# A change to a kernel

A Trainium2 kernel in Tile for eight cores. Each change is traced through the code before it is run; then its result is given, and at the end why.

## The inputs

From the reference program:

~~~python
kernel_name = 'mk_seq_postln_d1_jaxref_r4_233e1b'
_drawn_inputs = setup_float32
def setup_float32(seed: int=0):
    np.random.seed(seed)
    _w = jnp.asarray
    def _L0_attn_setup():
        import jax, jax.numpy as jnp
        import numpy as np
        D_MODEL = 512
        HEADS = 16
        HEAD_DIM = D_MODEL // HEADS
        key = jax.random.key(0)
        k1, k2, k3 = jax.random.split(key, 3)
        B, S = (1, 512)
        x = jax.random.normal(k1, (B, S, D_MODEL), dtype=jnp.float32)
        Wqkv_w = jax.random.normal(k2, (D_MODEL + 2 * HEAD_DIM, D_MODEL), dtype=jnp.float32) * D_MODEL ** (-0.5)
        Wqkv_b = jnp.zeros((D_MODEL + 2 * HEAD_DIM,), dtype=jnp.float32)
        out_w = jax.random.normal(k3, (D_MODEL, D_MODEL), dtype=jnp.float32) * D_MODEL ** (-0.5)
        out_b = jnp.zeros((D_MODEL,), dtype=jnp.float32)
        return {'x': x, 'Wqkv_w': Wqkv_w, 'Wqkv_b': Wqkv_b, 'out_w': out_w, 'out_b': out_b}
    _L0_attn_in = _L0_attn_setup()
    def _L0_ffn_setup():
        import jax, jax.numpy as jnp
        import numpy as np
        B, S, D, E, FF, TOPK = (4, 512, 512, 8, 128, 2)
        key = jax.random.key(0)
        k0, k1, k2, k3, k4 = jax.random.split(key, 5)
        x = jax.random.normal(k0, (B, S, D), dtype=jnp.float32)
        router_w = jax.random.normal(k1, (E, D), dtype=jnp.float32) * 0.02
        w1 = jax.random.normal(k2, (E, D, FF), dtype=jnp.float32) * 0.02
        w2 = jax.random.normal(k3, (E, FF, D), dtype=jnp.float32) * 0.02
        w3 = jax.random.normal(k4, (E, D, FF), dtype=jnp.float32) * 0.02
        return {'x': x, 'router_w': router_w, 'w1': w1, 'w2': w2, 'w3': w3}
    _L0_ffn_in = _L0_ffn_setup()
    _d = {'L0_attn_x': _L0_attn_in['x'], 'L0_attn_Wqkv_w': _L0_attn_in['Wqkv_w'], 'L0_attn_Wqkv_b': _L0_attn_in['Wqkv_b'], 'L0_attn_out_w': _L0_attn_in['out_w'], 'L0_attn_out_b': _L0_attn_in['out_b'], 'L0_ffn_router_w': _L0_ffn_in['router_w'], 'L0_ffn_w1': _L0_ffn_in['w1'], 'L0_ffn_w2': _L0_ffn_in['w2'], 'L0_ffn_w3': _L0_ffn_in['w3']}
    _x0 = _d['L0_attn_x']
    _d['L0_attn_x'] = jax.random.normal(jax.random.fold_in(jax.random.key(0), 1), (2, 2048, 512), dtype=_x0.dtype)
    del _x0
    return _d
def setup_float32(seed=0):
    import zlib
    import numpy as np
    out = dict(_drawn_inputs(seed))
    spreads = {'L0_attn_Wqkv_b': (0.0, 0.1), 'L0_attn_out_b': (0.0, 0.1)}
    factors = {'L0_ffn_router_w': 3.723, 'L0_ffn_w1': 3.29, 'L0_ffn_w2': 3.215, 'L0_ffn_w3': 3.214}
    for name, (base, spread) in spreads.items():
        noise = np.random.default_rng([zlib.crc32(name.encode()), seed]).standard_normal(out[name].shape)
        drawn = base * np.exp(spread * noise) if base else spread * noise
        out[name] = jnp.asarray(drawn.astype(out[name].dtype))
    for name, factor in factors.items():
        out[name] = (out[name] * factor).astype(out[name].dtype)
    return out
def setup_inputs():
    return {k: jnp.asarray(v).astype(jnp.bfloat16) for k, v in setup_float32(0).items()}
~~~

## The kernel

This version passes the check below. Parts that the changes do not touch are left out, as marked.

~~~python
from collections import deque
import numpy as np
import ml_dtypes
import concourse.bass as bass
import concourse.tile as tile
from concourse import mybir
from concourse.libnrt import PhysicalAddress, get_dma_mask_from_physical, logical_to_physical_core_id
F32 = mybir.dt.float32
F16 = mybir.dt.float16
BF = mybir.dt.bfloat16
ACTF = mybir.ActivationFunctionType
OP = mybir.AluOpType
SHIFT = 50.0
# ... lines 14 to 17 left out
WARM = 1.3
ET = mybir.EngineType
# ... lines 20 to 38 left out
def kernel(tc, ins, outs):
# ... lines 40 to 51 left out
    iota_dram = nc.inline_tensor(np.tile(np.arange(8, dtype=np.float32), (128, 1)), name="iota8")
    with (
# ... lines 54 to 68 stand in the diff
        goods = const([128, 8, 64], BF, "goods")
        unsafe = const([1, 1], mybir.dt.int32, "unsafe")
        recv = [const([128, 8, 512], BF, f"recv{s}") for s in range(4)]
        with tc.collective(
            replica_groups=[list(range(8))],
            shared_outs=[kvall[:], goods[:], slow_dram[:, :, :]] + [r[:] for r in recv],
            sems=7,
        ) as cc:
            pid_sp = nc.sync.partition_id()
            pid_v = nc.vector.partition_id()
            c_sp = nc.sync.snap(pid_sp % 4)
# ... lines 80 to 86 stand in the diff
            bq = const([128, 4], BF, "bq")
            mask = const([128, 32], BF, "mask")
            obb = const([128, 512], BF, "obb")
            own = const([128, 4, 512], BF, "own")
            rwn = const([8, 512], BF, "rwn")
            iota8 = const([128, 8], F32, "iota8")
# ... lines 93 to 98 stand in the diff
            nc.scalar.dma_start(bkv[:], bqkv[512:576].unsqueeze(0).broadcast_to([128, 64]))
            wq_v = wqkv[0:512, :].rearrange("(g p) d -> p g d", p=128)
            with tc.manual_schedule(engines={ET.SP}):
                for j in (0, 2):
                    nc.sync.dma_start(xt[:, j:j + 2, :], xv[bass.ds(c_sp, 1), :, j:j + 2, :].rearrange("o p j d -> (o p) j d"))
                nc.sync.dma_start(wqn[:, 0:2], wq_v[:, 0:2])
                with nc.allow_non_contiguous_dma(reason="small bias"):
                    nc.sync.dma_start(bq[:], bqkv[0:512].rearrange("(g p) -> p g", p=128))
                nc.sync.dma_start(wqn[:, 2:4], wq_v[:, 2:4])
                nc.sync.dma_start(mask[:], mask_dram[bass.ds(c_sp, 1)].rearrange("o p q -> (o p) q"))
            warm = const([128, 256], BF, "warm")
# ... lines 110 to 117 left out
            Vx = const([128, 4, 4, 33], F16, "Vx")
            nc.gpsimd.memset(Vx[:], 1.0)
# ... lines 120 to 129 stand in the diff
                n = 512 if dt == F32 else 1024
                free.rotate(-1)
# ... lines 132 to 152 left out
            def mtile(dt=F32):
                return psM.tile([128, 512 if dt == F32 else 1024], dt, name="M", tag="M")[:]
            accb = psA.tile([128, 512], F32, name="accb")
            cols = [0.0]
            def mm(o, lhsT, rhs, **kw):
                cols[0] += int(np.prod(o.shape[1:])) * lhsT.shape[0] / 128
                nc.tensor.matmul(o, lhsT=lhsT, rhs=rhs, **kw)
            def tp(o, i, ident):
                cols[0] += int(np.prod(o.shape[1:]))
                nc.tensor.transpose(o, i, ident)
            def keep_warm(n, o=None):
                for _ in range(n):
                    mm(accb[:, 264:512] if o is None else o[:, 0:248], lhsT=warm[:, 0:128], rhs=warm[:, 0:248], start=o is not None, stop=True, skip_group_check=True)
            man = tc.manual_schedule(engines={ET.PE, ET.Activation, ET.DVE})
            man.__enter__()
            nc.vector.memset(warm[:], 0.25)
            own_slot = [None] + [nc.vector.snap((pid_v // 4) * 4 + (pid_v + dl) % 4) for dl in range(1, 4)]
            early = const([128, 1], BF, "early")
# ... lines 171 to 179 stand in the diff
            nc.vector.tensor_copy(wkvT[:].rearrange("p k e -> p (k e)"), ps[:, 0:256])
            keep_warm(4)
            def halves(dst, src, g):
                if g % 2 == 0:
                    nc.scalar.copy(dst, src)
                else:
                    nc.vector.tensor_copy(dst, src)
# ... lines 187 to 199 left out
            for j in range(4):
                for k in range(4):
                    mm(pskv[:, j * 64:(j + 1) * 64], lhsT=xT[:, k, j * 128:(j + 1) * 128], rhs=wkvT[:, k, :],
                       start=(k == 0), stop=(k == 3), skip_group_check=True)
            nc.vector.tensor_tensor(
                kvn[:].rearrange("p (j e) -> p j e", j=4), pskv[:, 0:256].rearrange("p (j e) -> p j e", j=4),
                bkv[:].unsqueeze(1).broadcast_to([128, 4, 64]), op=OP.add)
            with tc.high_priority():
                cc.remote_dma_broadcast_einops(kvall[:], kvn[:], remote_sem=cc.sems[0], repeat="R p f -> S p R f")
            cc.wait_inc(cc.sems[0], 16, acquire=[kvall[:]])
            KT = const([128, 4, 512], F16, "KT")
            KM = const([128, 16, 128], F16, "KM")
            QT = const([128, 4, 512], F16, "QT")
# ... lines 213 to 219 stand in the diff
                nc.gpsimd.tensor_copy(Vx[:, dl, :, 0:32], kvr[:, :, 32:64])
            def build_k(dl, pst):
                for j in range(4):
                    mm(pst[:, j * 128:(j + 1) * 128], lhsT=kr[:, dl, j].rearrange("p r e -> p (r e)"),
                       rhs=ident16[:], start=True, stop=True, skip_group_check=True)
                inst = nc.vector.tensor_copy(KT[:, dl, :], pst)
                km[dl] = nc.gpsimd.tensor_copy(KM[:, :, 32 * dl:32 * dl + 32], KT[:, dl, :].rearrange("p (b i) -> p b i", i=32))
                return inst
# ... lines 228 to 231 left out
            def q_proj(s, g0, g1, ps):
                for g in range(g0, g1):
                    for k in range(4):
                        mm(ps[:, g * 128:(g + 1) * 128], lhsT=wqT[:, k, g * 128:(g + 1) * 128], rhs=xT[:, k, 128 * s:128 * s + 128],
                           start=(k == 0), stop=(k == 3), skip_group_check=True)
                nc.vector.tensor_tensor(
                    QT[:, g0:g1, 128 * s:128 * s + 128], ps[:, g0 * 128:g1 * 128].rearrange("p (g t) -> p g t", t=128),
                    bqf[:, g0:g1].unsqueeze(2).broadcast_to([128, g1 - g0, 128]), op=OP.add)
# ... lines 240 to 244 left out
            def remote_kv():
# ... lines 246 to 248 left out
            xb = const([128, 4, 512], F32, "xb")
            xb16 = const([128, 512], F16, "xb16")
            def early_loads():
                with tc.manual_schedule(engines={ET.SP}):
# ... lines 253 to 255 left out
                    nc.sync.dma_start(obb[:], ob[0:512].unsqueeze(0).broadcast_to([128, 512]))
                    nc.sync.dma_start(iota8[:], iota_dram[:, :])
                    nc.sync.dma_start(w1s[:], w1[:, :, :].rearrange("e (p k) f -> p e k f", k=4))
            def late_loads():
                with tc.manual_schedule(engines={ET.SP}):
                    d = nc.sync.dma_start(w3s[:], w3[:, :, :].rearrange("e (p k) f -> p e k f", k=4))
                    tc.add_manual_dep(d.ins, arrived[0].ins.name, mybir.DependencyInfo(mybir.DependencyClass.Sync, mybir.DependencyReason.DATA), reason="after the K/V exchange")
                    nc.sync.dma_start(w2s[:], w2[:, :, :].rearrange("e p d -> p e d"))
            def build_vm(ps):
                for dl in range(4):
                    for m in range(4):
                        mm(ps[32 * dl:32 * dl + 32, 128 * m:128 * m + 128], lhsT=ident16[:, 32 * m:32 * m + 32], rhs=Vx[:, dl, :, 0:32],
                           start=True, stop=True, skip_group_check=True)
                nc.vector.tensor_copy(VM[:, :, 0:32].rearrange("p (j m) e -> p m j e", m=4), ps.rearrange("p (m j e) -> p m j e", m=4, j=4))
            owT = const([128, 4, 512], BF, "owT")
            rwT = const([128, 4, 8], BF, "rwT")
            def prep_ow(g):
                def f():
                    ps = ctile(BF)
                    for k in range(4):
                        tp(ps[:, k * 128:(k + 1) * 128], own[:, k, g * 128:(g + 1) * 128], identb[:])
                    with tc.high_priority():
                        nc.vector.tensor_copy(owT[:, g, :], ps[:, 0:512])
                return f
            def prep_rw():
                ps = ctile(BF)
                for k in range(4):
                    tp(ps[:, k * 8:(k + 1) * 8], rwn[:, bass.ds(k, 128, 4)], identb[0:8, 0:8])
                nc.vector.tensor_copy(rwT[:].rearrange("p k e -> p (k e)"), ps[:, 0:32])
            steps = []
            done = {}
            second = []
            now = [0]
            def add_bg(slot, new):
                for name, kind, deps, fn in new:
                    steps.append(((slot, name), kind, [((slot, d), g) for d, g in deps], fn, now[0]))
            def run_bg(kind):
                for st in sorted(steps, key=lambda st: st[0][1] != "oproj"):
                    name, k, deps, fn, born = st
                    if k in kind and now[0] > born and all(d in done and now[0] - done[d] >= g for d, g in deps):
                        steps.remove(st)
                        done[name] = now[0]
                        return fn() or (lambda: None)
                return None
            def ctile(dt=F32):
                t = sbank(dt)[:, 0]
# ... lines 302 to 309 stand in the diff
                nc.vector.tensor_scalar(rs[:], mv[:, 1:2], 1e-5, None, op0=OP.add)
                rs2 = wp.tile([128, 1], F32, name="rs2")
                nc.gpsimd.tensor_tensor(rs2[:], rs[:], mhalf[:], op=OP.pow)
                return rs2
            def normalize(dst, src, stats, then=None):
                mv = wp.tile([128, 2], F32, name="mv")
                nc.vector.bn_aggr(mv[:], stats[:])
                rs2 = rstd(mv)
                def scale():
                    nc.vector.tensor_scalar(dst, src, mv[:, 0:1], rs2[:], op0=OP.subtract, op1=OP.mult)
# ... lines 320 to 378 left out
            def down_mm(st, es, ps, hf, start):
                for e in es:
                    mm(ps, lhsT=st["h"][:, e, :], rhs=w2s[:, e, hf * 256:hf * 256 + 256], start=(start and e == es[0]), stop=True, skip_group_check=True)
            def half(hf):
                return slice(hf * 256, hf * 256 + 256)
            def post_steps(s, send=None):
                st = {}
                def s_ctx():
                    ps = ctile(F16)
                    ctx_t(st, s, 0, ps)
                    ctx_t(st, s, 1, ps)
# ... lines 390 to 397 stand in the diff
                    nc.vector.bn_stats(stats[:, 0, :], y[:])
                    normalize(dst, y[:], stats, then)
                def s_oproj():
                    ps = mtile()
# ... lines 402 to 408 stand in the diff
                        tp(ps[:, k * 128:(k + 1) * 128], st["x1"][:, bass.ds(k, 128, 4)], ident16[:])
                    st["x1T"] = wp.tile([128, 4, 128], F16, name="x1T")
                    with tc.high_priority():
                        nc.vector.tensor_copy(st["x1T"][:].rearrange("p k q -> p (k q)"), ps[:, 0:512])
                def s_router():
                    ps = ctile()
                    router_mm(st, ps)
                    with tc.high_priority():
                        sc = router_copy(ps)
                    router_top2(st, sc, nc.gpsimd)
                def s_up1(eh):
                    def f():
                        ps = mtile()
                        up_mm(st, w1s, range(4 * eh, 4 * eh + 4), ps)
                        def evac():
                            x = mp.tile([128, 512], BF, name="xup")
                            nc.vector.tensor_copy(x[:], ps)
                            st["u", eh] = silu_u(x[:])
                        return evac
                    return f
                def s_up3(eh):
                    def f():
                        ps = mtile()
                        up_mm(st, w3s, range(4 * eh, 4 * eh + 4), ps)
                        def evac():
                            st["v", eh] = mp.tile([128, 512], BF, name="v")
                            nc.vector.tensor_tensor(st["v", eh][:], st["u", eh][:], ps, op=OP.mult)
                        return evac
                    return f
                def s_gate():
                    ps = mtile(F16)
                    gate_tp(st, range(8), ps)
                    def evac():
                        for eh in range(2):
                            nc.vector.tensor_tensor(h_out(st, range(4 * eh, 4 * eh + 4)), st["v", eh][:], ps[:, eh * 512:(eh + 1) * 512], op=OP.mult)
                    return evac
                def s_down0():
                    st["ps"] = mtile()
                    for e in range(4):
                        mm(st["ps"], lhsT=st["h"][:, e, :], rhs=w2s[:, e, :], start=(e == 0), stop=True, skip_group_check=True)
                    second.append(s_down1)
# ... lines 450 to 456 stand in the diff
                        ("gate", "M", [("router", 3), ("up3b", 1)], s_gate), ("down", "M", [("gate", 1)], s_down0)]
            def flag_send():
                ge = wp.tile([128, 64], F32, name="ge")
                r = rec[:].rearrange("p s h -> p (s h)")
                nc.gpsimd.tensor_scalar(ge[:], r, REC_LO, None, op0=OP.is_ge)
                le = wp.tile([128, 64], F32, name="le")
                nc.gpsimd.tensor_scalar(le[:], r, REC_HI, None, op0=OP.is_le)
                nc.gpsimd.tensor_tensor(good[:], ge[:], le[:], op=OP.mult)
# ... lines 465 to 484 left out
            def normalize_halves(dst, o):
# ... lines 486 to 492 left out
                nc.vector.scalar_tensor_tensor(nmr[:], mv[:, 0:1], -1.0, rs[:], op0=OP.mult, op1=OP.mult)
                nc.scalar.activation(dst[:, half(1)], o[1], ACTF.Identity, bias=nmr[:], scale=rs[:])
                nc.vector.tensor_scalar(dst[:, half(0)], o[0], mv[:, 0:1], rs[:], op0=OP.subtract, op1=OP.mult)
            def tail():
                st = tst
                pt = sbank(F16)[:, 0]
                ctx_t(st, 3, 1, pt)
                nc.vector.tensor_copy(st["ctxT"][:, 2:4].rearrange("p g q -> p (g q)"), pt[:, 256:512])
                keep_warm(3)
                for hf in range(2):
                    for g in (2, 3):
                        mm(st["o"][hf], lhsT=st["ctxT"][:, g, :], rhs=owT[:, g, half(hf)], start=False, stop=True, skip_group_check=True)
                keep_warm(17)
                st["x1"] = wp.tile([128, 512], F16, name="x1")
                normalize_halves(st["x1"], st["o"])
                st["x1T"] = wp.tile([128, 4, 128], F16, name="x1T")
                for p, pt in enumerate([mtile(F16), sbank(F16)[:, 0]]):
                    for k in (2 * p, 2 * p + 1):
                        tp(pt[:, (k % 2) * 128:(k % 2) * 128 + 128], st["x1"][:, bass.ds(k, 128, 4)], ident16[:])
# ... lines 512 to 515 left out
                pu = [mtile(), accb[:]]
# ... lines 517 to 541 left out
            def send(s):
                for arm in tc.SwitchCoreId([mybir.EngineType.Pool, mybir.EngineType.SP], n=NODE_CORES):
                    me = arm.logical % 8
                    dst = PhysicalAddress.from_phys(logical_to_physical_core_id(arm.logical - me), node_id=arm.node_id_4)
                    total = 0
                    for r in range(1, 8):
                        total += bin(get_dma_mask_from_physical(logical_to_physical_core_id(arm.logical - me + r), dst.phys)).count("1")
                    if me:
                        cc.remote_dma(recv[s][:, me, :], osb[:, s, :], remote_sem=cc.sems[1 + s], pid=dst.pnc, routing_id=dst.rid,
                                      dma_engine_mask=get_dma_mask_from_physical(arm.pa.phys, dst.phys))
                    else:
                        cc.wait_entry_barrier(synchronizes=[])
                        cc.wait_inc(cc.sems[1 + s], total, acquire=[recv[s][:]])
# ... lines 555 to 658 stand in the diff
                                        src[:, :, 0:32], rc.unsqueeze(2).broadcast_to([128, 8, 32]), op=OP.mult)
                if slow:
                    return
                if hh == 1 and s != 3:
                    add_bg(s, post_steps(s, send))
# ... lines 664 to 732 stand in the diff
            assert not steps
            man.__exit__(None, None, None)
            def slow_path():
                smask = pp.tile([128, 512], BF, name="smask", tag="P")
                nc.sync.dma_start(smask[:], smask_dram[bass.ds(c_sp, 1)].rearrange("o p q -> (o p) q"))
                onesk = warm[:, 0:128]
                nc.vector.memset(onesk, 1.0)
                negm = xt[:]
                nc.gpsimd.tensor_tensor(xb[:, 3, :], xt[:, 3, :], obb[:], op=OP.add)
                for s in range(4):
# ... lines 743 to 745 left out
                    for h in range(16):
# ... lines 747 to 755 left out
                        for p in range(2 if s else 0):
                            f = sbank()
                            for i in range(2):
                                mm(f[:, i, 0:128 * s], lhsT=q, rhs=KT[32 * r:32 * r + 32, 2 * p + i, 0:128 * s],
                                   start=True, stop=True, skip_group_check=True)
                            nc.vector.tensor_reduce(mx[:, h, p + 1:p + 2], f[:, :, 0:128 * s], axis=mybir.AxisListType.XY, op=OP.max)
                    m1 = wp.tile([128, 16], F32, name="m1")
                    nc.vector.tensor_reduce(m1[:], mx[:], axis=mybir.AxisListType.X, op=OP.max)
                    mw = pp.tile([128, 16, 32], BF, name="mw", tag="P")
                    nc.vector.tensor_scalar(mw[:], m1[:].unsqueeze(2).broadcast_to([128, 16, 32]), -1.0, None, op0=OP.mult)
                    ps = mtile(BF)
                    for g in range(4):
# ... lines 768 to 780 stand in the diff
                            evac()
                        if second:
                            second.pop()()()
                        run_all()
                inc = cc.remote_dma_broadcast_einops(slow_dram[:, :, :], osb[:].rearrange("p s d -> p (s d)"), remote_sem=cc.sems[6], repeat="R p f -> S R p f")
# ... lines 786 to 793 left out
~~~

## The check

Each version is built for the chip and then run in the instruction-level simulator with its race detector on. The run must end, and the outputs must be finite and agree with the reference within bounds. A version can fail by a data race, a semaphore race, a deadlock, NaN or inf, wrong values, a read of memory that it has not written, or a refusal by the build. The simulator fills memory that was never written with NaN and refuses most reads of bytes that still belong to an earlier tile. Tile gives a tile its slot at its first write; tiles of one tag take their slots in the order in which the code first writes them, while other ready work may be reordered; a deadlock over slots is found when the kernel is built.

## Change 1, to the kernel above

~~~diff
--- before.py
+++ after.py
@@ -54,15 +54,15 @@
         tc.tile_pool(name="const", bufs=1) as cp,
         tc.tile_pool(name="work", bufs=2) as wp,
         tc.tile_pool(name="moe", bufs=3) as mp,
-        tc.tile_pool(name="probs", bufs=8) as pp,
+        tc.tile_pool(name="probs", bufs=12) as pp,
         tc.tile_pool(name="psS0", bufs=1, space=PSUM) as psS0,
         tc.tile_pool(name="psS1", bufs=1, space=PSUM) as psS1,
         tc.tile_pool(name="psS2", bufs=1, space=PSUM) as psS2,
         tc.tile_pool(name="psA", bufs=1, space=PSUM) as psA,
         tc.tile_pool(name="psM", bufs=1, space=PSUM) as psM,
     ):
-        def const(shape, dt, name):
-            return cp.tile(shape, dt, name=name)
+        def const(shape, dt, name, **kw):
+            return cp.tile(shape, dt, name=name, **kw)
         kvn = const([128, 256], F16, "kvn")
         kvall = const([128, 8, 256], F16, "kvall")
         good = const([128, 64], BF, "good")
@@ -80,7 +80,7 @@
             xt = const([128, 4, 512], BF, "xt")
             xv = x[0].rearrange("(j p c) d -> c p j d", p=128, c=4)
             wkvn = const([64, 512], BF, "wkvn")
-            wqn = const([128, 4, 512], BF, "wqn")
+            wqn = const([128, 4, 512], BF, "wqn", tag="wqn_osb")
             identb = const([128, 128], BF, "identb")
             ident16 = const([128, 128], F16, "ident16")
             bkv = const([128, 64], BF, "bkv")
@@ -93,6 +93,7 @@
             w1s = const([128, 8, 4, 128], BF, "w1s")
             w3s = const([128, 8, 4, 128], BF, "w3s")
             w2s = const([128, 8, 512], BF, "w2s")
+            xT, wqT = w2s[:, 0:4], w2s[:, 4:8]
             nc.scalar.dma_start(identb[:], idb_dram[:, :])
             nc.scalar.dma_start(wkvn[:], wqkv[512:576, :])
             nc.scalar.dma_start(ident16[:], id16_dram[:, :])
@@ -120,10 +121,11 @@
             VM = const([128, 16, 33], F16, "VM")
             nc.gpsimd.memset(VM[:], 1.0)
             Pd = {}
-            for m in range(1, 4):
-                for a in range(6):
-                    t = const([128, 2, 2, 128], BF, f"Pd{m}_{a}")
-                    nc.gpsimd.memset(t[:, :, :, 0:32 * m], 0.0)
+            for m in range(4):
+                for a in range(4):
+                    t = const([128, 2, 4, 128], BF, f"Pd{m}_{a}")
+                    if m:
+                        nc.gpsimd.memset(t[:, :, :, 0:32 * m], 0.0)
                     Pd[m, a] = t
             free = deque([(psS0, "S0"), (psS1, "S1"), (psS2, "S2")])
             def sbank(dt=F32):
@@ -171,9 +173,7 @@
             nc.vector.tensor_copy(early[:], warm[:, bass.ds(own_slot[1], 1)])
             mm(accb[:], lhsT=warm[:, 0:128], rhs=warm[:].unsqueeze(1).broadcast_to([128, 2, 256]), start=True, stop=True, skip_group_check=True)
             keep_warm(NWARM)
-            xT = const([128, 4, 512], BF, "xT")
             wkvT = const([128, 4, 64], BF, "wkvT")
-            wqT = const([128, 4, 512], BF, "wqT")
             ps = mtile(BF)
             for k in range(4):
                 tp(ps[:, k * 64:(k + 1) * 64], wkvn[:, k * 128:(k + 1) * 128], identb[0:64, 0:64])
@@ -213,7 +213,7 @@
             bqf = const([128, 4], F32, "bqf")
             nc.vector.tensor_copy(bqf[:], bq[:])
             km = {}
-            kr = const([128, 4, 4, 4, 32], F16, "kr")
+            kr = const([128, 4, 4, 4, 32], F16, "kr", tag="kr_ctx")
             def repeat_k(dl, kv):
                 kvr = kv.rearrange("p (j e) -> p j e", j=4)
                 nc.vector.tensor_copy(kr[:, dl], kvr[:, :, 0:32].unsqueeze(2).broadcast_to([128, 4, 4, 32]))
@@ -302,8 +302,7 @@
                 free.rotate(1)
                 return t
             rec = const([128, 4, 16], F32, "rec")
-            ctx = const([128, 4, 512], F16, "ctx")
-            osb = const([128, 4, 512], BF, "osb")
+            osb = const([128, 4, 512], BF, "osb", tag="wqn_osb")
             out_v = out.rearrange("b (s p c) d -> b s p c d", s=4, p=128, c=4)
             def rstd(mv):
                 rs = wp.tile([128, 1], F32, name="rs")
@@ -390,8 +389,8 @@
                     st["ctxT"] = wp.tile([128, 4, 128], F16, name="ctxT")
                     with tc.high_priority():
                         nc.vector.tensor_copy(st["ctxT"][:].rearrange("p g q -> p (g q)"), ps[:, 0:512])
-                def residual(ps, name, res, dst, then=None):
-                    y = wp.tile([128, 512], F32, name=name)
+                def residual(ps, res, dst, then=None):
+                    y = wp.tile([128, 512], F32, name="y")
                     with tc.high_priority():
                         nc.vector.tensor_tensor(y[:], ps, res, op=OP.add)
                     stats = wp.tile([128, 1, 6], F32, name="stats")
@@ -402,7 +401,7 @@
                     for g in range(4):
                         mm(ps, lhsT=st["ctxT"][:, g, :], rhs=owT[:, g, :], start=(g == 0), stop=(g == 3))
                     st["x1"] = wp.tile([128, 512], F16, name="x1")
-                    return lambda: residual(ps, "y", xb[:, s, :], st["x1"][:])
+                    return lambda: residual(ps, xb[:, s, :], st["x1"][:])
                 def s_x1t():
                     ps = ctile(F16)
                     for k in range(4):
@@ -450,7 +449,7 @@
                 def s_down1():
                     for e in range(4, 8):
                         mm(st["ps"], lhsT=st["h"][:, e, :], rhs=w2s[:, e, :], start=False, stop=True, skip_group_check=True)
-                    return lambda: residual(st["ps"], "y2", st["x1"][:], osb[:, s, :], (lambda: send(s)) if send else None)
+                    return lambda: residual(st["ps"], st["x1"][:], osb[:, s, :], (lambda: send(s)) if send else None)
                 return [("ctx", "C", [], s_ctx), ("oproj", "M", [("ctx", 1)], s_oproj), ("x1t", "C", [("oproj", 3)], s_x1t),
                         ("router", "C", [("x1t", 1)], s_router), ("up1a", "M", [("x1t", 1)], s_up1(0)), ("up1b", "M", [("up1a", 1)], s_up1(1)),
                         ("up3a", "M", [("up1a", 2)], s_up3(0)), ("up3b", "M", [("up1b", 2), ("up3a", 1)], s_up3(1)),
@@ -555,104 +554,116 @@
                         nc.sync.dma_start(out_v[0, s, :, 0, :], osb[:, s, :])
                         nc.sync.dma_start(out_v[0, s, :, 1:4, :], recv[s][:, 1:4, :])
                         nc.sync.dma_start(out_v[1, s, :, :, :], recv[s][:, 4:8, :])
-            def width(kb):
-                return 128 - 32 * kb[2] if kb[0] == "d" else 128
-            def segment(s, hh, kbs, part, merge):
-                gl, cur, off = [], [], 0
-                for kb in kbs:
-                    if off + 2 * width(kb) > 512:
-                        gl.append(cur)
-                        cur, off = [], 0
-                    cur.append(kb)
-                    off += 2 * width(kb)
-                gl.append(cur)
-                return [dict(s=s, hh=hh, kbs=g, first=i == 0, last=i == len(gl) - 1, part=part, merge=merge) for i, g in enumerate(gl)]
-            parts = {(2, 0): [("f", 0, 0), ("f", 1, 0)], (2, 1): [("f", 0, 0), ("f", 1, 0)], (3, 0): [("f", 0, 0), ("f", 1, 0)],
-                     (1, 0): [("f", 0, dl) for dl in range(4)]}
+            def width(m):
+                return 128 - 32 * m
+            def item_cols(it):
+                return 256 if it[0] == "f" else 4 * width(it[2])
+            def full(s, hh):
+                return [("f", s, hh, j, dl) for dl in range(4) for j in range(s)]
+            def pack(items):
+                res, cur = [], []
+                for it in items:
+                    if sum(map(item_cols, cur)) + item_cols(it) > 512:
+                        res.append(cur)
+                        cur = []
+                    cur.append(it)
+                return [sorted(g, key=lambda it: it[0] != "f") for g in res + [cur]]
+            parts = {(2, 0): full(2, 0)[:2], (2, 1): full(2, 1)[:2], (3, 0): full(3, 0)[:2], (1, 0): full(1, 0), (1, 1): full(1, 1)}
             part_no = {p: i for i, p in enumerate(parts)}
-            seq = []
-            for (s, hh), kbs in parts.items():
-                seq += segment(s, hh, kbs, True, False)
-            for s in (0, 1, 2, 3):
-                for hh in range(2):
-                    f = [("f", j, dl) for dl in range(4) for j in range(s)]
-                    f = [kb for kb in f if kb not in parts.get((s, hh), [])]
-                    d = [("d", s, m) for m in range(4)]
-                    kbs = d[:2] + f[:1] + d[2:] + f[1:] if s >= 2 else f + d
-                    seq += segment(s, hh, kbs, False, (s, hh) in parts)
-            pacc = const([128, 4, 264], F32, "pacc")
-            def kT_ap(kb, r):
-                if kb[0] == "f":
-                    return KT[32 * r:32 * r + 32, kb[2], 128 * kb[1]:128 * kb[1] + 128]
-                return KM[32 * r:32 * r + 32, 4 * kb[1] + kb[2], :]
-            def scores(u, warm_n=0, negmax=None):
-                s, hh = u["s"], u["hh"]
+            items = [it for p in parts.values() for it in p]
+            items += [("D", 0, 0), ("D", 0, 1), ("D", 0, 3), ("D", 0, 2), ("D", 1, 2), ("D", 1, 0), ("D", 1, 1), ("D", 1, 3)]
+            rest = {(s, hh): [it for it in full(s, hh) if it not in parts.get((s, hh), [])] for s in range(4) for hh in range(2)}
+            f2, f3 = (rest[s, 0] + rest[s, 1] for s in (2, 3))
+            items += [("D", 2, 0), ("D", 2, 1), ("D", 2, 3), ("D", 2, 2)] + f2 + f3[:1]
+            items += [("D", 3, 0), ("D", 3, 1), ("D", 3, 3), ("D", 3, 2)] + f3[1:]
+            groups = pack(items)
+            def segments(items, part):
+                res = {}
+                for it in items:
+                    for hh in range(2):
+                        if it[0] == "D":
+                            res.setdefault((it[1], hh), []).append(("d", it[1], hh, it[2]))
+                        elif it[2] == hh:
+                            res.setdefault((it[1], hh), []).append(it)
+                return deque((key, op, i == 0, i == len(res[key]) - 1, part) for key in sorted(res, key=lambda k: (list(parts).index(k) if part else k))
+                             for i, op in enumerate(res[key]))
+            n_part = sum(map(len, parts.values()))
+            avq = segments(items[:n_part], True) + segments(items[n_part:], False)
+            probs = {}
+            ctx = const([128, 4, 512], F16, "ctx", tag="kr_ctx")
+            pacc = const([128, 5, 264], F32, "pacc")
+            def kT_ap(it, r):
+                if it[0] == "f":
+                    return KT[32 * r:32 * r + 32, it[4], 128 * it[3]:128 * it[3] + 128]
+                return KM[32 * r:32 * r + 32, 4 * it[1] + it[2], :]
+            def scores(its, negmax=None):
                 tiles = [sbank(), sbank()]
-                for _ in range(warm_n):
-                    mm(tiles[0][:, 0, 0:256], lhsT=warm[:, 0:128], rhs=warm[:], start=True, stop=True, skip_group_check=True)
                 off = 0
-                for kb in u["kbs"]:
-                    w = width(kb)
-                    for r2 in range(2):
-                        for ch in range(2):
-                            r = 2 * ch + r2
-                            mm(tiles[ch][:, r2, off:off + 2 * w], lhsT=kT_ap(kb, r),
-                                             rhs=QT[32 * r:32 * r + 32, 2 * hh:2 * hh + 2, 128 * s + 128 - w:128 * s + 128],
-                                             start=True, stop=True, skip_group_check=True)
-                            if negmax:
-                                mm(tiles[ch][:, r2, off:off + 2 * w], lhsT=negmax[0][32 * r:32 * r + 1, :],
-                                   rhs=negmax[1][32 * r:32 * r + 1, 2 * hh:2 * hh + 2, 128 * s + 128 - w:128 * s + 128],
-                                   start=False, stop=True, skip_group_check=True)
-                    off += 2 * w
+                for it in its:
+                    s = it[1]
+                    for hh in (0, 1) if it[0] == "D" else (it[2],):
+                        w = width(it[2]) if it[0] == "D" else 128
+                        for r2 in range(2):
+                            for ch in range(2):
+                                r = 2 * ch + r2
+                                mm(tiles[ch][:, r2, off:off + 2 * w], lhsT=kT_ap(it, r),
+                                   rhs=QT[32 * r:32 * r + 32, 2 * hh:2 * hh + 2, 128 * s + 128 - w:128 * s + 128],
+                                   start=True, stop=True, skip_group_check=True)
+                                if negmax:
+                                    mm(tiles[ch][:, r2, off:off + 2 * w], lhsT=negmax[0][32 * r:32 * r + 1, :],
+                                       rhs=negmax[1][32 * r:32 * r + 1, 2 * hh:2 * hh + 2, 128 * s + 128 - w:128 * s + 128],
+                                       start=False, stop=True, skip_group_check=True)
+                        off += 2 * w
                 return tiles
             cnt = {}
-            def exps(u, tile_, shift=SHIFT):
-                kbs, res, off = u["kbs"], [], 0
-                nf = 0
-                while nf < len(kbs) and kbs[nf][0] == "f":
-                    nf += 1
+            def exps(n, its, ch, tile_, shift=SHIFT):
+                nf = sum(it[0] == "f" for it in its)
                 if nf:
                     P = pp.tile([128, 2, nf, 2, 128], BF, name=f"P{nf}", tag="P")
                     nc.scalar.activation(P[:].rearrange("p r k g q -> p r (k g q)"), tile_[:, :, 0:256 * nf], ACTF.Exp, bias=-shift, scale=SCALE)
-                    res = [P[:, :, i] for i in range(nf)]
-                    off = 256 * nf
-                for kb in kbs[nf:]:
-                    w, m = width(kb), kb[2]
-                    if m == 0:
-                        P = pp.tile([128, 2, 2, 128], BF, name="Pm0", tag="P")
-                    else:
-                        n = cnt.get(m, 0)
-                        cnt[m] = n + 1
-                        P = Pd[m, n % 6]
-                    src = tile_[:, :, off:off + 2 * w].rearrange("p r (g q) -> p r g q", g=2)
+                    for i, it in enumerate(its[:nf]):
+                        probs[it, ch] = n, P[:, :, i]
+                off = 256 * nf
+                for it in its[nf:]:
+                    _, s, m = it
+                    w = width(m)
+                    a = cnt.get(m, 0)
+                    cnt[m] = a + 1
+                    P = Pd[m, a % 4]
+                    src = tile_[:, :, off:off + 4 * w].rearrange("p r (g q) -> p r g q", g=4)
                     nc.scalar.activation(P[:, :, :, 128 - w:128], src, ACTF.Exp, bias=-shift, scale=SCALE)
                     nc.gpsimd.tensor_tensor(P[:, :, :, 32 * m:32 * m + 32], P[:, :, :, 32 * m:32 * m + 32],
-                                            mask[:].unsqueeze(1).unsqueeze(1).broadcast_to([128, 2, 2, 32]), op=OP.mult)
-                    off += 2 * w
-                    res.append(P[:])
-                return res
-            def av(u, ch, P, slow=False):
-                acc = accb[:, 0:264].rearrange("p (h e) -> p h e", h=8)
-                for i, kb in enumerate(u["kbs"]):
-                    v = Vx[:, kb[2], kb[1], :] if kb[0] == "f" else VM[:, 4 * kb[1] + kb[2], :]
-                    for r2 in range(2):
-                        for g in range(2):
-                            h = 4 * g + 2 * ch + r2
-                            mm(acc[:, h, :], lhsT=P[i][:, r2, g, :], rhs=v,
-                                             start=(u["first"] and i == 0 and ch == 0 and r2 == 0 and g == 0),
-                                             stop=True, skip_group_check=True)
-                if not (u["last"] and ch == 1):
-                    return
-                s, hh = u["s"], u["hh"]
-                if u["part"]:
-                    with tc.high_priority():
-                        nc.vector.tensor_copy(pacc[:, part_no[s, hh], :], accb[:, 0:264])
+                                            mask[:].unsqueeze(1).unsqueeze(1).broadcast_to([128, 2, 4, 32]), op=OP.mult)
+                    off += 4 * w
+                    for hh in range(2):
+                        probs[("d", s, hh, m), ch] = n, P[:, :, 2 * hh:2 * hh + 2]
+            acc = accb[:, 0:264].rearrange("p (h e) -> p h e", h=8)
+            def av(queue, n, budget, lag=2):
+                while queue and budget:
+                    (s, hh), op, first, last, part = queue[0]
+                    if (op, 1) not in probs or n - probs[op, 1][0] < (lag if op[0] == "d" else 1):
+                        return 0, False
+                    queue.popleft()
+                    budget -= 1
+                    v = Vx[:, op[4], op[3], :] if op[0] == "f" else VM[:, 4 * s + op[3], :]
+                    for ch in range(2):
+                        _, P = probs.pop((op, ch))
+                        for r2 in range(2):
+                            for g in range(2):
+                                mm(acc[:, 4 * g + 2 * ch + r2, :], lhsT=P[:, r2, g, :], rhs=v,
+                                   start=(first and ch == 0 and r2 == 0 and g == 0), stop=True, skip_group_check=True)
+                    if last:
+                        end_segment(s, hh, part, queue is not avq)
+                        return budget, True
+                return budget, False
+            def end_segment(s, hh, part, slow):
+                if part:
+                    nc.vector.tensor_copy(pacc[:, part_no[s, hh], :], accb[:, 0:264])
                     return
                 src = acc
-                if u["merge"]:
+                if (s, hh) in parts and not slow:
                     src = wp.tile([128, 8, 33], F32, name="accs")
-                    with tc.high_priority():
-                        nc.vector.tensor_tensor(src[:], acc, pacc[:, part_no[s, hh], :].rearrange("p (h e) -> p h e", h=8), op=OP.add)
+                    nc.vector.tensor_tensor(src[:], acc, pacc[:, part_no[s, hh], :].rearrange("p (h e) -> p h e", h=8), op=OP.add)
                 rc = rec[:, s, 8 * hh:8 * hh + 8]
                 nc.vector.reciprocal(rc, src[:, :, 32])
                 nc.vector.tensor_tensor(ctx[:, s, 256 * hh:256 * hh + 256].rearrange("p (h d) -> p h d", h=8),
@@ -664,69 +675,61 @@
                 if hh == 0 and s == 3:
                     add_bg(3, [("ctx", "C", [], tail_ctx0)])
             cols[0], need = 0, 2500
-            tiles = scores(seq[0])
-            late = {0: [remote_kv, lambda: q_proj(1, 0, 2, mtile())], 1: [lambda: build_k(2, mtile())], 2: [lambda: q_proj(0, 0, 2, mtile())],
-                    3: [lambda: build_vm(mtile())], 4: [lambda: q_proj(0, 2, 4, mtile())], 6: [lambda: q_proj(1, 2, 4, mtile())],
-                    8: [lambda: q_proj(3, 2, 4, mtile())]}
+            tiles = scores(groups[0])
+            late = {0: [remote_kv, lambda: q_proj(1, 0, 2, mtile())], 1: [lambda: build_k(2, mtile())], 2: [lambda: q_proj(1, 2, 4, mtile())],
+                    3: [lambda: q_proj(0, 0, 2, mtile())], 4: [lambda: q_proj(0, 2, 4, mtile())], 5: [lambda: build_vm(mtile())],
+                    6: [lambda: q_proj(3, 2, 4, mtile())]}
             soon = {1: [lambda: build_k(1, mtile())], 2: [lambda: build_k(3, mtile())]}
             early_loads()
-            def act_time(n):
-                kbs = seq[min(n, len(seq) - 1)]["kbs"]
-                return 0.06 * (len(kbs) - (kbs[0][0] == kbs[-1][0] == "f")) + 0.42 * sum(width(kb) for kb in kbs) / 128
-            def long_enough(n):
-                return act_time(n) + 2 * act_time(n + 1) > 0.5
-            prev = None
-            for n, u in enumerate(seq):
+            for n, u in enumerate(groups):
                 run_next()
-                P0 = exps(u, tiles[0])
-                P1 = exps(u, tiles[1])
+                for ch in range(2):
+                    exps(n, u, ch, tiles[ch])
                 flush()
                 if n == 0:
                     q_proj(2, 2, 4, mtile())
-                if n + 1 < len(seq):
-                    tiles = scores(seq[n + 1])
+                if n + 1 < len(groups):
+                    tiles = scores(groups[n + 1])
                     for f in soon.get(n, []):
                         f()
-                if prev:
-                    av(prev[0], 0, prev[1])
-                    av(prev[0], 1, prev[2])
+                left, ended = av(avq, n, 3)
                 for f in late.get(n, []):
                     f()
                 if n == 4:
                     late_loads()
                     add_bg(9, [(f"ow{g}", "C", [], prep_ow(g)) for g in range(4)] + [("rw", "C", [], prep_rw)])
-                if 4 <= n < 8:
-                    j = n - 4
-                    nc.vector.tensor_tensor(xb[:, j, :] if j < 3 else xb16[:], xt[:, j, :], obb[:], op=OP.add)
                 old = len(scales)
                 evac = None
                 if second:
                     evac = second.pop()()
-                elif long_enough(n):
+                else:
                     evac = run_bg("M")
-                if long_enough(n):
-                    run_bg("C")
+                run_bg("C")
                 if evac:
                     evac()
-                if n < len(seq) - 2:
+                if 4 <= n < 8:
+                    j = n - 4
+                    nc.vector.tensor_tensor(xb[:, j, :] if j < 3 else xb16[:], xt[:, j, :], obb[:], op=OP.add)
+                if ended:
+                    left, ended = av(avq, n, left)
+                if n < len(groups) - 2:
                     run_scales(old)
                     short = max(0, int(np.ceil((need - cols[0]) / 248)))
-                    keep_warm(short, mtile() if short and prev and prev[0]["last"] and not second else None)
-                    need = max(need, cols[0] - 600) + max(2300, WARM * sum(4 * 2 * width(kb) / 1.2 for kb in seq[n + 1]["kbs"]))
+                    keep_warm(short, mtile() if short and ended and not second else None)
+                    need = max(need, cols[0] - 600) + 2300
                 now[0] += 1
-                prev = (u, P0, P1)
             def fill():
                 now[0] += 9
                 run_all()
                 evac = second.pop()() if second else run_bg("MC")
                 if evac:
                     evac()
-            print("left", [x[0] for x in steps], len(seq))
+            print("left", [x[0] for x in steps], len(groups), len(avq))
             while steps or second:
                 fill()
             tail_pre()
-            av(prev[0], 0, prev[1])
-            av(prev[0], 1, prev[2])
+            while avq:
+                av(avq, 99, 9)
             run_all()
             flag_send()
             tail()
@@ -768,13 +771,14 @@
                         tp(ps[:, 128 * g:128 * g + 128], mw[:, 4 * g:4 * g + 4, :].rearrange("p r e -> p (r e)"), identb[:])
                     nc.vector.tensor_copy(negm[:, :, 128 * s:128 * s + 128], ps[:, 0:512].rearrange("p (g q) -> p g q", g=4))
                 for s in range(4):
-                    for hh in range(2):
-                        kbs = [("f", j, dl) for dl in range(4) for j in range(s)] + [("d", s, m) for m in range(4)]
-                        for u in segment(s, hh, kbs, False, False):
-                            t = scores(u, 0, (onesk, negm))
-                            ps = [exps(u, t[ch], 0.0) for ch in range(2)]
-                            for ch in range(2):
-                                av(u, ch, ps[ch], True)
+                    items = [("D", s, m) for m in (0, 1, 3, 2)] + full(s, 0) + full(s, 1)
+                    queue = segments(items, False)
+                    for its in pack(items):
+                        t = scores(its, (onesk, negm))
+                        for ch in range(2):
+                            exps(0, its, ch, t[ch], 0.0)
+                        while av(queue, 9, 9)[1]:
+                            pass
                     for _, _, _, fn in post_steps(s):
                         evac = fn()
                         if evac:
~~~

### Trace

1. Hunks in order.
 - `probs` goes from 8 to 12 slots; `const` takes a tag.
 - `wqn` and `osb` share tag `wqn_osb`; `kr` and `ctx` share `kr_ctx`.
 - `xT, wqT = w2s[:, 0:4], w2s[:, 4:8]` replaces two own tiles.
 - `Pd` becomes 4 m by 4 tiles of `[128, 2, 4, 128]`.
 - `y` and `y2` become one name.
 - Score work is repacked into `groups`; the AV work becomes a queue `avq` with a budget of 3 per trip; `pacc` has 5 rows.
 - `late` is reordered, the `long_enough` gate goes, and the slow path uses the new functions.

2. Tag `wqn_osb`: both tiles are 4*512*2 = 4096 bytes. `wqn` feeds the wq transposes in the prologue (their lines are left out); `osb` is first written by `residual` of the down step, far later. Tile gives the slot at that first write, after the release that waits for the accessors of `wqn`. No cycle is seen, since nothing reading `wqn` depends on `osb`.

3. Tag `kr_ctx`: `kr` is 4*4*4*32*2 = 4096 bytes, `ctx` 4096. The last printed read of `kr` is `build_k(3, mtile())` in `soon` at n=2. `ctx` is first written in `end_segment` with `part` false, which step 5 puts at n=11. That order closes it.

4. Groups by hand, 512 columns each. The parts hold 2+2+2+4+4 = 14 full items, so g0 to g6. Then (0,0) is g7, (0,1)+(0,3) g8, (0,2)+(1,2) g9, (1,0) g10, (1,1)+(1,3) g11, (2,0) g12, (2,1)+(2,3) g13, (2,2)+f2[0] g14. The remaining 11 of f2 plus f3[0] fill g15 to g20. The diagonals of s=3 start g21, g22 and g23 (with f3[1]), and f3[2..21] fill g24 to g33. There are 34 groups.

5. Does the AV queue fall behind the buffers? Trips n=1 to 7 consume g0 to g6, one group behind. At n=9 one diagonal goes, n=10 two, n=11 ends (0,0) and takes m0 and m1 of (0,1), n=12 ends (0,1) and starts (1,0). n=13 ends (1,0), n=15 ends (1,1), n=18 ends (2,0), n=21 ends (2,1), n=28 ends (3,0). At n=33 f3[20] and f3[21] remain for the final `while avq`.

6. `Pd[m, a % 4]`: each diagonal item takes two tiles, so s=2 reuses those of s=0. `exps(12)` rewrites m=0, whose last read for (0,1) was issued at n=11. `exps(13)` rewrites m=1 (read at 11) and m=3 (read at 12). `exps(14)` rewrites m=2, read at 12. s=3 at g21 reuses s=1 tiles, read by n=15. Every old read precedes its overwrite in the code.

7. `probs`: 12 slots hold six groups with full items. g20 needs the tiles of g14, consumed at n=16. g25 needs g17, whose f2[6] goes at n=20. g28 needs g20, whose f3[0] goes at n=22. g30 needs g24, consumed by n=26. The releasing matmuls precede the needed exps, so the slots make no cycle.

8. Query readiness: g3 needs `q_proj(1, 0, 2)` (n=0); g5, scored at n=4, needs `q_proj(1, 2, 4)` (n=2); g7, scored at n=6, needs `q_proj(0, ...)` from n=3 and n=4. `build_vm` at n=5 precedes the first diagonal AV at n=9. g21, the first consumer of `QT` groups 2 and 3 for s=3, is scored at n=20, after `q_proj(3, 2, 4)` at n=6. The order of `QT` holds; its operands need the next step.

9. Who owns the bytes of `w2s` at n=6? `late_loads()` runs at n == 4, after that trip's `late` list, and contains `nc.sync.dma_start(w2s[:], w2[:, :, :].rearrange("e p d -> p e d"))`. This covers all of `w2s[:, 0:8]`, hence all of `xT` and `wqT`. The reads up to `q_proj(0, 2, 4)` at n=4 come before it in the code and get a write-after-read wait. Two trips later `6: [lambda: q_proj(3, 2, 4, mtile())]` executes `lhsT=wqT[:, k, g * 128:(g + 1) * 128], rhs=xT[:, k, 128 * s:128 * s + 128]`. By code order these are reads of the DMA's result.

10. Is that a race? Tile tracks accesses to the one tile `w2s`, so the matmuls wait for the DMA. The DMA itself waits for earlier PE reads and, through the w3s dependency ahead of it, the K/V exchange. No cycle follows, and the bytes are written and finite. The matmul legally multiplies w2[4+k] by w2[k].

11. Consequence: `QT[:, 2:4, 384:512]` becomes products of w2 blocks plus bias. With w2 of spread about 0.064, such a product has spread about 0.064² * sqrt(512) = 0.09, where a true query has about 1. Scores of heads 8 to 15 for s=3 go nearly flat instead of spreading by about 1. `exp(-50)` at these scores is still a finite bf16 value, so no NaN appears. The ctx half for a quarter of the rows is wrong, moving x1 and the router input. The slow path would not heal it in the printed lines, which read the same `QT`.

12. Size: the attention output is small beside the residual, with an error of a few percent of a unit, but systematic over 512 rows per batch, and some top-2 choices change whole expert outputs. The bounds are not printed, so a lenient bound is the remaining doubt.

13. Remaining places. `pacc` has rows for `part_no` 0 to 4. `end_segment` merges only when not slow. Space: probs +8192, Pd +14336, pacc +1056, less 8192, 8192 and 4096, is +3104 bytes; the total cannot be formed from the printed lines. `accb` restarts with `first` per segment, and DVE reads it before the next start, a dependency Tile tracks.

14. Forecast: the overwritten `xT`/`wqT` at n=6 is certain on every schedule and gives finite wrong queries. Slots and reuse counts close; space is only a possibility. Wrong values are expected first.

Verdict before the run: it gives wrong values (chance of passing: 7 in 100).

### Result

The version deadlocked.

~~~text
concourse.bass_interp.DeadlockException: Deadlock detected!
Tile x1_1633 (needed by I-1679, InstTensorScalarPtr from kernel.py::318) is waiting for a slot of tag 'x1' (without tag= or offset=, a tile's tag is its name) of pool 'work' (bufs=2); all of that tag's slots are held by x1_1070, x1_1216.
Tile M_1770 (needed by I-1771, InstMatmult from kernel.py::161) is waiting for a slot of tag 'M' (without tag= or offset=, a tile's tag is its name) of pool 'psM' (bufs=1); all of that tag's slots are held by M_1674.
If the tiles on a line above must be live at the same time, raise bufs= for their tag or give some of them another tag.
Core 0, ins I-1723, InstTensorTensor from kernel.py::395 deadlocked waiting for instruction I-1679, InstTensorScalarPtr from kernel.py::318 to start in instruction I-1723
Core 0, ins I-1725, InstBNStats from kernel.py::397 deadlocked waiting for instruction I-1723, InstTensorTensor from kernel.py::395 to complete in instruction I-1725
Core 0, ins I-1727, InstBNStatsAggregate from kernel.py::315 deadlocked waiting for instruction I-1725, InstBNStats from kernel.py::397 to complete in instruction I-1727
Core 0, ins I-1729, InstTensorScalarPtr from kernel.py::309 deadlocked waiting for instruction I-1727, InstBNStatsAggregate from kernel.py::315 to complete in instruction I-1729
Core 0, ins I-1731, InstTensorTensor from kernel.py::311 deadlocked waiting for instruction I-1729, InstTensorScalarPtr from kernel.py::309 to complete in instruction I-1731
Core 0, ins I-1772, InstMatmult from kernel.py::161 deadlocked waiting for instruction I-1771, InstMatmult from kernel.py::161 to start in instruction I-1772
Core 0, ins I-1773, InstMatmult from kernel.py::161 deadlocked waiting for instruction I-1772, InstMatmult from kernel.py::161 to start in instruction I-1773
Core 0, ins I-1776, InstMatmult from kernel.py::161 deadloc
~~~

## Trying a fix

The message says `x1_1633` finds both `x1` slots held by `x1_1070` and `x1_1216`, and I-1723, the `y` add, waits for I-1679, the scale that writes `x1_1633`, to start. Recounted: slots s=0, 1 and 2 finish their second halves at n=12, 15 and 21. `ctx` for s=2 runs at 22 and `run_bg` sorts its `oproj` first at 23, so `down` of s=0 moves to 24 and its `residual` to 25. That residual is the last reader of the first `x1` and the reader of `M_1674`, but DVE order puts it behind I-1679. `M_1770` waits in turn. The faster `avq` with the `long_enough` gate removed set this off. Three `x1` must be live: pool `moe` has three slots, with no order changed. The cut message shows no more. Separately, steps 9 to 11 hold: `q_proj(3, 2, 4)` reads `w2s` after its load, so it moves before `late_loads()`.

~~~diff
--- before.py
+++ after.py
@@ -401,5 +401,5 @@
                     for g in range(4):
                         mm(ps, lhsT=st["ctxT"][:, g, :], rhs=owT[:, g, :], start=(g == 0), stop=(g == 3))
-                    st["x1"] = wp.tile([128, 512], F16, name="x1")
+                    st["x1"] = mp.tile([128, 512], F16, name="x1")
                     return lambda: residual(ps, xb[:, s, :], st["x1"][:])
                 def s_x1t():
@@ -503,5 +503,5 @@
                         mm(st["o"][hf], lhsT=st["ctxT"][:, g, :], rhs=owT[:, g, half(hf)], start=False, stop=True, skip_group_check=True)
                 keep_warm(17)
-                st["x1"] = wp.tile([128, 512], F16, name="x1")
+                st["x1"] = mp.tile([128, 512], F16, name="x1")
                 normalize_halves(st["x1"], st["o"])
                 st["x1T"] = wp.tile([128, 4, 128], F16, name="x1T")
@@ -678,6 +678,6 @@
             tiles = scores(groups[0])
             late = {0: [remote_kv, lambda: q_proj(1, 0, 2, mtile())], 1: [lambda: build_k(2, mtile())], 2: [lambda: q_proj(1, 2, 4, mtile())],
-                    3: [lambda: q_proj(0, 0, 2, mtile())], 4: [lambda: q_proj(0, 2, 4, mtile())], 5: [lambda: build_vm(mtile())],
-                    6: [lambda: q_proj(3, 2, 4, mtile())]}
+                    3: [lambda: q_proj(0, 0, 2, mtile())], 4: [lambda: q_proj(0, 2, 4, mtile()), lambda: q_proj(3, 2, 4, mtile())],
+                    5: [lambda: build_vm(mtile())]}
             soon = {1: [lambda: build_k(1, mtile())], 2: [lambda: build_k(3, mtile())]}
             early_loads()
~~~

Three `x1` slots cover s=0, 1 and 2, and the tail's tile comes after every down residual, so no scale waits for a later one. The cost is one slot, 1024 bytes per partition. The moved projection reads `xT` and `wqT` before the load of `w2s`, which then waits for it. `x1T` and `y` never need a third live tile by the count. The SBUF total and tiles in left-out lines are the remaining risk, judged moderate. Chance of passing: 77 in 100.

The patched version passed the check.

The run confirms that a third `x1` slot ends the build's deadlock and that, with `q_proj(3, 2, 4, mtile())` ahead of `late_loads()`, the values pass; the patched version was not run on a chip. No run tested the two changes of the patch apart, so the wrong values of the early load are not shown by a run. The removal of the `long_enough` gate did not help to set the deadlock off: `act_time` gives at least 0.42 for every segment before the change, so `act_time(n) + 2 * act_time(n + 1) > 0.5` held in every trip. The patch cures the fault, for 1024 bytes per partition and two projections in the trip n=4.

## Why change 1 failed

A tile's slot goes to a later tile of its tag only after its last use; for the `x1` of `post_steps` that is a read on DVE, as is the first write, and `manual_schedule` fixes DVE's order, so with two slots the last reader of one of the two holders must stand in DVE's order before the third tile's first write. Tags sharing `bufs` slots comes from the message. Before the change, by the same count, the second halves of s=0, 1 and 2 end at n=9, 15 and 25, so slot 0's down is issued at n=21 and slot 2's oproj only at n=27.

The second fault, read from the code, follows another rule: `xT` and `wqT` are slices of `w2s`, so every projection has to be issued in the code before the load. A projection issued later waits for the load and reads its bytes. Before the change, `xT` and `wqT` were tiles of their own, so the load at n=4 could not touch them.

The trace in hindsight. No step visited the background steps. Step 5 computed the ends of the segments, but no step carried them into `run_bg`. Step 14's "Slots and reuse counts close" rested on `probs`, `Pd` and the shared const tags only; tag `x1` of pool `work` was not counted. The printed `add_bg` dependencies, such as `("x1t", "C", [("oproj", 3)], s_x1t)`, and the sort key give the collision at n=23, and `tc.tile_pool(name="work", bufs=2)` shows two slots for three live tiles.

Steps 9 to 11 describe a second fault that is real in the code, but the build deadlock is met first. Step 14 expected the wrong values first, yet the failing version stopped before it had any outputs. The patched version does not have that fault: its `late` list for n=4 issues both remaining projections before `late_loads()`.

To carry over. When a change moves the trips at which work becomes ready in a manually ordered kernel, replay the background queue trip by trip and count the live tiles of each tag from first write to last reader against its `bufs`, including tags that the diff leaves alone.
